# A change to a kernel

A Trainium2 kernel in raw Bass. Each change is traced through the code before it is run; then its result is given, and at the end why.

## The inputs

From the reference program:

~~~python
kernel_name = 'mk_conv_seq_d2_conv_nchw256_r4_4a30dc'
~~~

The reference program's inputs, by name, type and shape:

~~~text
x: float32 [8, 64, 32, 32]
L0_conv_ln1_scale: float32 [64]
L0_conv_ln1_bias: float32 [64]
L0_conv_w_qkv: float32 [64, 192]
L0_conv_b_qkv: float32 [192]
L0_conv_w_proj: float32 [64, 64]
L0_conv_b_proj: float32 [64]
L0_conv_rel_bias_table: float32 [225, 8]
L0_conv_ln2_scale: float32 [64]
L0_conv_ln2_bias: float32 [64]
L0_conv_w_mlp1: float32 [64, 256]
L0_conv_b_mlp1: float32 [256]
L0_conv_w_mlp2: float32 [256, 64]
L0_conv_b_mlp2: float32 [64]
L1_conv_pw1_w: float32 [64, 64]
L1_conv_pw1_b: float32 [64]
L1_conv_fc1_w: float32 [128, 64]
L1_conv_fc1_b: float32 [128]
L1_conv_fc2_w: float32 [64, 128]
L1_conv_fc2_b: float32 [64]
L1_conv_off_w: float32 [6, 64]
L1_conv_off_b: float32 [6]
L1_conv_dw3: float32 [64, 1, 3, 3]
L1_conv_dw5: float32 [64, 1, 5, 5]
L1_conv_dw7: float32 [64, 1, 7, 7]
L1_conv_pw_w: float32 [64, 192]
L1_conv_pw_b: float32 [64]
~~~

## The kernel

This version passes the check below. Parts that the changes do not touch are left out, as marked.

~~~python
import numpy as np
import concourse.bass as bass
from concourse import mybir
from contextlib import ExitStack
B, C, H, W = 8, 64, 32, 32
WS, NH, HD = 8, 8, 8
NB4 = B // 2
PIX = H * W
COLS = NB4 * PIX
G = 512
NG = COLS // G
NW = G // (WS * WS)
T = WS * WS
HIDDEN = 4 * C
KS = C // 2
KERNELS = (3, 5, 7)
TAP = 7
PAD = TAP // 2
PATCH = WS * (2 * WS - 1)
PITCH = W // 2 + 2
PLANE = PITCH * (H + 2 * PAD) // 2 + 1
STREAM = 2 * (PLANE + PITCH) - 1
IMAGE = 3 * STREAM
NIMAGE = 3
SHIFTS = 128 // KS
NKT = (TAP + 1) // SHIFTS * TAP
NTAP = NKT
# ... lines 28 to 35 left out
SPAN = (H // 2 - 1) * PITCH + W // 2
SHIFTED = 2 * PITCH + 3 + SPAN
GATES = ((0, 1), (1, 1), (2, NB4 - 2))
# ... lines 39 to 50 left out
        for block, shift in enumerate(SHIFT_OF):
# ... lines 52 to 76 left out
def _columns(sizes):
    at, n = {}, 0
    for name, size in sizes.items():
        at[name] = (n, n + size)
# ... lines 81 to 87 left out
def conv_seq_kernel(nc, d, out):
    F32, F32R = mybir.dt.float32, mybir.dt.float32r
    ALU, ACT, AX = mybir.AluOpType, mybir.ActivationFunctionType, mybir.AxisListType
    ctx = ExitStack()
    with ctx:
        attention_memory = ExitStack()
        def sb(name, shape, dt=F32, stack=ctx):
            return stack.enter_context(nc.sbuf_tensor(name, shape, dt))
        def sem(name):
            return ctx.enter_context(nc.semaphore(name))
# ... lines 98 to 108 left out
        vec = weight("vec")
        proj_w = weight("proj_w")
        mlp2_w = weight("mlp2_w").rearrange("p (f c) -> p f c", f=2)
        pw1_w, fc1_w, fc2_w, off_w = (weight(n) for n in ("pw1_w", "fc1_w", "fc2_w", "off_w"))
        fuse_w = weight("fuse_w").rearrange("p (m c) -> p m c", c=C)
# ... lines 114 to 120 left out
        mlp1_bias = sb("mlp1_bias", [128, 2])
        eps = sb("eps", [128, 1])
        square_logvar = sb("square_logvar", [128, 2, G])
        square, logvar = square_logvar[:, 0, :], square_logvar[:, 1, :]
        square_logvar2 = sb("square_logvar2", [128, 2, G])
        square2, logvar2 = square_logvar2[:, 0, :], square_logvar2[:, 1, :]
# ... lines 127 to 133 stand in the diff
            return sb(name, shape, dt, attention_memory)
        q_heads = at("q_heads", [128, 2, NH, NW // 2, 2, T], F32R)
        k_blocks = at("k_blocks", [128, 2, 2, 2, NW // 2, 2 * T], F32R)
        k_heads = at("k_heads", [128, NH, G], F32R)
        q_blocks = at("q_blocks", [128, 2, NW, 2 * T], F32R)
        probs = at("probs", [128, NW, NH * T])
# ... lines 140 to 156 left out
        attention_memory.close()
        images = sb("images", [128, NIMAGE, 2, IMAGE], F32R)
        shifted = sb("shifted", [128, 2, 2, 3, SHIFTED], F32R)
        conv_w0 = sb("conv_w0", [128, 2, NTILE, 2 * C], F32R)
# ... lines 161 to 173 stand in the diff
        tap_w = tap_memory[:, 0:3 * B * NTAP].rearrange("p (m b t) -> p m b t", m=3, b=B)
        ones = tap_memory[:, 3 * B * NTAP:]
        def gate_memory(space, nb):
# ... lines 177 to 183 stand in the diff
                a0 += size
            return out
        gates = tuple(gate_memory(m[:], nb) for m, (_, nb) in zip((gate0_memory, gate1_memory, gate2_memory), GATES))
        psum = ctx.enter_context(nc.psum_tensor("psum", [128, 8, 512], F32))
        NORM, MISC0, MISC1, MAX0, PROB0, PV = 0, 1, 2, 3, 5, 7
        VAR2_LAST = 2
        S = {n: sem(n) for n in (
            "zeroed", "k_blocks_zeroed", "k_blocks_set", "q_blocks_set", "k_heads_set", "q_heads_set0", "q_heads_set1", "v_set", "eps_set", "center_in", "consts_in", "x_first", "x_in0", "x_in1", "x_in2", "x_in3", "qkv_in", "raw_in", "weights_in", "rel_in0", "rel_in1",
            "pe_qkv_bias", "dv_qkv_bias", "qkv_ready", "pe_biases", "weights_ready", "dv_rel_flipped", "dv_rel_high", "dv_rel_low", "dv_center", "dv_scaled", "dv_high",
            "x_high", "ac_x1", "gauge_in0", "gauge_in1", "dv_gauge", "dv_rel_whole", "key_rows_set", "x_low", "square_low", "x1_low", "square2_low", "dv_whole2", "dv_high2",
# ... lines 194 to 205 stand in the diff
        def stripe(t, s):
            return t[:, s * (G // 2):(s + 1) * (G // 2)].rearrange("p (w a b) -> p w a b", a=WS, b=WS)
        def image_rows(part, b4, half, stream, planes):
            first = stream * STREAM + (half * 8 + 1) * PITCH + 1
            step = PLANE + PITCH
            rows = images[:, b4 % NIMAGE, part, first:first + (planes - 1) * step + 8 * PITCH - 2]
            return bass.AP(rows.tensor, rows.offset, [list(rows.ap[0]), [step, planes], [PITCH, 8], [1, W // 2]])
        def columns(part, b4, half):
            return image_rows(part, b4, half, ODD, 4)
        def pair_columns(part, b4, half):
# ... lines 216 to 235 stand in the diff
        def max_bank(w):
            return psum[:, MAX_BANKS[w % len(MAX_BANKS)], :]
        def low_part(engine, whole, high, low):
            return engine.tensor_tensor(low, whole, high.bitcast(F32), ALU.subtract)
# ... lines 240 to 243 left out
        def low_of_x1(engine, c):
            engine.wait_ge(S["ac_x1"], c + 1)
            low_part(engine, x1[:, bass.ds(c * G, G)], parts[:, 0, :], parts[:, 1, :]).then_inc(S["x1_low"], 1)
# ... lines 247 to 287 left out
        def _(sp):
            def load_x(b4, columns, done):
                for bh in range(2):
                    sp.dma_start(x[bh * C:(bh + 1) * C, b4 * PIX + columns.start:b4 * PIX + columns.stop],
                                 d["x"][bh * NB4 + b4, :, columns]).then_inc(done, 16)
# ... lines 293 to 296 left out
            def load_bias(n, name):
                src = bass.AP(d[name].tensor, d[name].offset, [[side * NH, WS], [NH, WS], [1, run]])
                for half in range(2):
                    rows = rel_raw[half * T:(half + 1) * T, n, :, :]
                    sp.dma_start(rows.rearrange("p f h -> p (f h)")[:, 0:run], src).then_inc(S[f"rel_in{n}"], 16)
# ... lines 302 to 342 left out
            def copy_images(b4, bh):
                sp.wait_ge(S["po_images"], NBORDER + 2 * b4 + 2)
# ... lines 345 to 356 left out
            def move_low(u, bh, moves):
                sp.wait_ge(S["low_weights"], u + 1)
                move(bh, 1, moves, "lo_in")
            def store(b4, bh):
                sp.wait_ge(S["dv_result"], 2 * b4 + bh + 1)
                sp.dma_start(out[bass.ds(bh * NB4 + b4, 1), :, :].rearrange("b c f -> (b c) f"),
                             x2[bh * C:(bh + 1) * C, bass.ds(b4 * PIX, PIX)]).then_inc(S["out_done"], 16)
# ... lines 364 to 369 left out
            for i in range(NB4 - 1):
                for bh in range(2):
                    sp.wait_ge(S["pe_conv"], 2 * i + bh + 1)
# ... lines 373 to 379 left out
        def _(pool):
            pool.memset(k_blocks[:, :, :, 1].bitcast(F32).rearrange("p h s w t -> p (h s) (w t)"), 0.0).then_inc(S["k_blocks_zeroed"], 1)
            pool.memset(gaps[:], 0.0).then_inc(S["zeroed"], 1)
# ... lines 383 to 414 left out
            def step(g, nxt, far, after, prev, par):
# ... lines 416 to 454 left out
            def low_image(n, b4, half):
# ... lines 456 to 458 left out
                pool.tensor_tensor(pair_columns(1, b4, half), by_rows(pair_sums[:, half, :]),
                                   pair_columns(0, b4, half).bitcast(F32), ALU.subtract).then_inc(S["po_images"], 1)
# ... lines 461 to 465 left out
            pool.wait_ge(S["pe_mlp1"], 4 * NG)
# ... lines 467 to 470 left out
        def _(act):
            act.dma_start(consts[:, 0:NFIRST], d["consts"][:, 0:NFIRST]).then_inc(S["center_in"], 16)
            act.dma_start(vec, d["weights"][:, 0:_WAT["vec"][1]]).then_inc(S["qkv_in"], 16)
# ... lines 474 to 481 left out
            act.activation(v_blocks[:].rearrange("p a (b c) -> p (a b) c", c=32),
                           const("sum_columns").unsqueeze(1).to_broadcast([128, 2 * NW * NH, 32]), ACT.Copy).then_inc(S["v_set"], 1)
# ... lines 484 to 491 left out
            def inverse_deviation(n):
                act.wait_ge(S["pe_var"], n + 1)
                act.activation(logvar, psum[:, MISC0, :], ACT.Ln, bias=eps[:, 0:1]).then_inc(S["ac_log"], 1)
                act.wait_ge(S["ac_log"], n + 1)
                act.activation(rstd[:], logvar, ACT.Exp, scale=-0.5).then_inc(S["ac_rstd"], 1)
            def evacuate_k(n, par):
# ... lines 498 to 503 left out
                act.activation(k_parts[:, par, :, 0, :], halves(psum[:, MISC1, :]), ACT.Identity, bias=qkv_bias[:, 1:2]).then_inc(S["ac_k_high"], 1)
            def evacuate_q(n, par):
# ... lines 506 to 511 left out
                act.activation(q_parts[:, par, :, 0, :], by_window(psum[:, MISC0, :]), ACT.Identity, bias=q_bias[:, 0:1]).then_inc(S["ac_q_high"], 1)
# ... lines 513 to 529 left out
            def evacuate_projection(c):
                act.wait_ge(S["pe_proj"], c + 1)
                act.activation(projected[:], psum[:, MISC1, :], ACT.Identity, bias=proj_bias[:, 0:1]).then_inc(S["ac_proj"], 1)
            def high_of_x1(c):
                act.wait_ge(S["dv_x1"], c + 1)
                act.copy(parts[:, 0, :], x1[:, bass.ds(c * G, G)]).then_inc(S["ac_x1"], 1)
# ... lines 536 to 539 left out
            def inverse_deviation2(c):
                act.wait_ge(S["pe_var2"], c + 1)
                act.activation(logvar2, psum[:, VAR2_LAST if isinstance(c, int) and c == NG - 1 else MISC0, :], ACT.Ln, bias=eps[:, 0:1]).then_inc(S["ac_log2"], 1)
# ... lines 543 to 546 left out
            def step(g, nxt, far, after, prev, par):
# ... lines 548 to 581 left out
            act.dma_start(weights[:, _WAT["vec"][1]:], d["weights"][:, _WAT["vec"][1]:]).then_inc(S["weights_in"], 16)
# ... lines 583 to 622 left out
            def gelu(n, par, blocks=range(4)):
                for m in blocks:
                    act.wait_ge(S["pe_mlp1"], 4 * n + m + 1)
                    act.activation(hidden[:, par, m, :], psum[:, HIDDEN0 + m, :], ACT.Gelu,
                                   bias=mlp1_bias[:, m % 2:m % 2 + 1]).then_inc(S["ac_gelu"], 1)
            def relu(n, b4, half):
                act.wait_ge(S["pe_pw1"], n + 1)
                act.wait_ge(S["po_images"], n + NBORDER - 1)
# ... lines 631 to 637 stand in the diff
                mem, n = gates[k], 2 * GATES[k][1]
                act.wait_ge(S["gate_dve"], k * GATE_STEPS + 5)
                act.activation(mem["score_tanh"][0:n], mem["score_row"][0:n], ACT.Tanh, scale=0.5).then_inc(S["gate_act"], 1)
                act.wait_ge(S["gate_dve"], k * GATE_STEPS + 6)
                act.activation(mem["offset"], mem["offset"], ACT.Tanh).then_inc(S["gate_act"], 1)
                act.wait_ge(S["gate_act"], k * GATE_ACT + 2)
                act.activation(mem["gain"], mem["offset"], ACT.Tanh, scale=0.5).then_inc(S["gate_act"], 1)
                act.activation(mem["shift"], mem["offset"], ACT.Tanh).then_inc(S["gate_act"], 1)
            def even_high(u, bh):
                act.wait_ge(S["dv_whole"], u + 1)
                if not (isinstance(u, int) and u < 2):
                    act.wait_ge(S["pe_conv"], u - 1)
                act.copy(conv_w[bh][:, 0, :, 0:C], whole_w[:, bh].rearrange("p h t c -> p (h t) c")).then_inc(S["ac_high"], 1)
# ... lines 651 to 656 left out
            def odd_low(u, bh):
                act.wait_ge(S["low_weights"], u + 1)
# ... lines 659 to 661 left out
                even_high(u, bh)
                odd_high(u, bh)
                odd_low(u, bh)
            def keep_shared(u, bh):
# ... lines 666 to 676 stand in the diff
            evacuate_projection(NG - 1)
            gelu(1, 1, range(2, 4))
            high_of_x1(NG - 1)
            gelu(2, 0, range(0, 2))
# ... lines 681 to 691 stand in the diff
            gelu(5, 1)
# ... lines 693 to 700 stand in the diff
            gate(1)
            even_high(1, 1)
            odd_high(1, 1, range(1))
            relu(7, 3, 1)
# ... lines 705 to 716 left out
        def _(pe):
# ... lines 718 to 721 left out
            def centered(n):
# ... lines 723 to 725 left out
                if not (isinstance(n, int) and n < 4):
                    pe.wait_ge(S["dv_whole2"], n - 3)
# ... lines 728 to 771 left out
            def scores(g, w):
# ... lines 773 to 783 left out
                bank = psum[:, PROB0 + w % 2, :]
# ... lines 785 to 790 left out
            def weighted_values(g, quad, par, nxt=None):
# ... lines 792 to 797 left out
                for p in range(4):
                    for hh in range(2):
                        for j in range(4):
                            w, head = 4 * quad + p, 4 * hh + j
                            at = (w * NH + head) * 32
# ... lines 803 to 810 left out
            def centered2(c):
# ... lines 812 to 814 left out
                else:
                    pe.wait_ge(S["dv_whole2"], c)
                over_channels(NORM, 0).then_inc(S["pe_xc2"], 1)
            def variance2(c):
                pe.wait_ge(S["square2_low"], c + 1)
                bank = MISC0
                if isinstance(c, int) and c == NG - 1:
                    pe.wait_ge(S["ac_proj"], NG)
                    bank = VAR2_LAST
# ... lines 824 to 828 left out
                over_channels(bank, 1).then_inc(S["pe_var2"], 1)
            def step(g, nxt, far, prev, par):
# ... lines 831 to 904 left out
            def mlp1(n, blocks=range(4)):
                pe.wait_ge(S["dv_normed2"], 2 * n + 2)
                for m in blocks:
                    bh, f = m // 2, m % 2
                    if n > 0:
                        pe.wait_ge(S["ac_gelu"], 4 * n + m - 3)
                    for part in range(2):
                        ins = pe.matmul(psum[:, HIDDEN0 + m, :], mlp1_w[:, part, f * 128:(f + 1) * 128],
                                        normed2[:, bh, bass.ds(n * G, G)], start=part == 0, stop=part == 1)
# ... lines 914 to 939 stand in the diff
                pe.matmul(psum[:, GATE, 8:8 + 6 * n], ones, mem["off_products"].rearrange("p b t -> p (b t)"), start=True, stop=True)
                pe.matmul(psum[:, GATE, 0:n], fc1_w, gaps[:, 0, 2 * GATES[k][0]:2 * GATES[k][0] + n], start=True,
                          stop=True).then_inc(S["gate_pe"], 1)
            def gate_scores(k):
                mem, n = gates[k], 2 * GATES[k][1]
                pe.wait_ge(S["gate_dve"], k * GATE_STEPS + 4)
                pe.matmul(psum[0:n, GATE, 64:64 + C], mem["fc1_out"], fc2_w, start=True, stop=True).then_inc(S["gate_pe"], 1)
            def gate_spread(k):
                mem, n = gates[k], 2 * GATES[k][1]
                a = _AT["batch_of_row"][0]
                pe.wait_ge(S["gate_dve"], k * GATE_STEPS + 11)
                pe.matmul(psum[:, GATE, 128:128 + n * C], ones[0:n, :], mem["diag"][0:n], start=True, stop=True)
                pe.matmul(psum[:, GATE, 0:n], mem["score_rep"][0:n], consts[0:n, a:a + n], start=True, stop=True).then_inc(S["gate_pe"], 1)
# ... lines 953 to 956 left out
            mlp2(0, 0)
            mlp1(2)
            centered2(NG - 1)
            mlp2(1, 1)
            variance2(NG - 1)
# ... lines 962 to 988 stand in the diff
                for i, (h, (slot, column)) in enumerate((h, tile) for h in range(NKT // TAP) for tile in tiles):
                    first = h * (SHIFTS // 2) * PITCH + column
                    for part in range(2 - w_part):
                        ins = pe.matmul(psum[:, CONV[bh][g], 0:SPAN], conv_w[bh][:, w_part, h * NSLOT + slot, :], shifted[:, bh, part, stream, first:first + SPAN],
                                        start=i == 0 and w_part + part == 0, stop=i == last and w_part == 1)
                return ins
            def high_weights_in(b4, bh):
                u = 2 * b4 + bh
                if isinstance(b4, int) and b4 == 0:
                    pe.wait_ge(S["po_no_row"], bh + 1)
                    pe.wait_ge(S[f"hi_in{bh}"], 32)
                    pe.wait_ge(S["ac_odd_high"], bh + 1)
                    if bh == 0:
                        pe.wait_ge(S["ac_gelu"], 4 * NG)
# ... lines 1003 to 1009 stand in the diff
                pe.wait_ge(S[f"shift_in{bh}"], 16 * SHIFTS * (b4 + 1))
            def low_passes(b4, bh):
                u = 2 * b4 + bh
                if not (isinstance(b4, int) and b4 == 0):
                    pe.wait_ge(S["ac_odd"], u - 1)
                pe.wait_ge(S[f"lo_in{bh}"], 32 * b4 + 48)
                passes(bh, 1, 0).then_inc(S["pe_shared"], 1)
                passes(bh, 1, 1)
                passes(bh, 1, 2).then_inc(S["pe_conv"], 1)
            def high_passes(b4, bh):
                high_weights_in(b4, bh)
                for g in range(3):
                    passes(bh, 0, g)
# ... lines 1023 to 1031 stand in the diff
            passes(1, 0, 1)
            gate_means(2)
            passes(1, 0, 2)
            gate_scores(2)
            low_passes(0, 1)
            high_passes(1, 0)
            gate_spread(2)
            low_passes(1, 0)
            high_passes(1, 1)
            low_passes(1, 1)
            with pe.Fori(2, NB4) as b4:
                for bh in range(2):
# ... lines 1044 to 1046 left out
        def _(dve):
# ... lines 1048 to 1062 left out
            dve.tensor_tensor(qkv_bias[:], psum[:, PV, 0:3], vec[:, 4:7], ALU.add).then_inc(S["dv_qkv_bias"], 1)
            dve.wait_ge(S["dv_qkv_bias"], 1)
            dve.tensor_scalar(q_bias[:], qkv_bias[:, 0:1], SCALE, None, ALU.mult).then_inc(S["qkv_ready"], 1)
            def other_weights():
                dve.wait_ge(S["raw_in"], 16)
                dve.wait_ge(S["pe_biases"], 1)
                dve.tensor_scalar(mlp1_raw, mlp1_raw, vec[:, 2:3], None, ALU.mult).then_inc(S["dv_scaled"], 1)
# ... lines 1070 to 1074 left out
                dve.tensor_tensor(proj_bias[:], psum[:, PV, 5:6], vec[:, 7:8], ALU.add).then_inc(S["weights_ready"], 1)
# ... lines 1076 to 1093 left out
            def keys_bias():
                dve.wait_ge(S["rel_in0"], 32)
                rows = patches(0)
# ... lines 1097 to 1107 left out
            def normalise(n):
                dve.wait_ge(S["ac_rstd"], n + 1)
                dve.tensor_tensor(normed[:], psum[:, NORM, :], rstd[:], ALU.mult).then_inc(S["dv_normed"], 1)
            def k_low(n, par):
                dve.wait_ge(S["ac_k_high"], n + 1)
                dve.scalar_tensor_tensor(k_parts[:, par, :, 1, :], halves(psum[:, MISC1, :]), qkv_bias[:, 1:2],
                                         k_parts[:, par, :, 0, :].bitcast(F32), ALU.add, ALU.subtract).then_inc(S["dv_k_low"], 1)
            def q_low(n, par):
                dve.wait_ge(S["ac_q_high"], n + 1)
                dve.scalar_tensor_tensor(q_parts[:, par, :, 1, :], by_window(psum[:, MISC0, :]), q_bias[:, 0:1],
                                         q_parts[:, par, :, 0, :].bitcast(F32), ALU.add, ALU.subtract).then_inc(S["dv_q_low"], 1)
            def take_maximum(n, w):
                dve.wait_ge(S["pe_max"], NW * n + w + 1)
                dve.tensor_reduce(maxima[:].rearrange("p (s h w) -> p s w h", s=2, h=NH)[:, w // (NW // 2), w % (NW // 2), :], max_bank(w).rearrange("p (h t) -> p h t", t=T),
                                  AX.X, ALU.max).then_inc(S["dv_max"], 1)
# ... lines 1123 to 1133 left out
            def divide_by_sums(g, quad):
# ... lines 1135 to 1139 left out
                for hh in range(2):
                    mine = slice(hh * blocks, (hh + 1) * blocks)
# ... lines 1142 to 1147 left out
            def add_residual(c):
                dve.wait_ge(S["ac_proj"], c + 1)
                for s in range(2):
                    ins = dve.tensor_tensor(x_view(c, s), stripe(projected, s), x_view(c, s), ALU.add)
                ins.then_inc(S["dv_x1"], 1)
            def normalise2(c):
                dve.wait_ge(S["ac_rstd2"], c + 1)
                dve.tensor_tensor(rstd2[:], psum[:, NORM, :], rstd2[:], ALU.mult).then_inc(S["dv_whole2"], 1)
# ... lines 1156 to 1162 stand in the diff
                    r = slice(bh * C, (bh + 1) * C)
                    ins = dve.tensor_copy(normed2[r, bh, bass.ds(c * G, G)], rstd2[r, :])
                ins.then_inc(S["dv_high2"], 1)
            def low_of_normed2(c, bh):
# ... lines 1167 to 1170 left out
            def step(g, nxt, far, prev, older, par):
# ... lines 1172 to 1225 left out
            add_mlp(0)
            low_of_square2(dve, NG - 1)
            for bh in range(2):
                low_of_normed2(NG - 2, bh)
# ... lines 1230 to 1236 stand in the diff
            def step_done(k, n):
                dve.wait_ge(S["gate_dve"], k * GATE_STEPS + n)
# ... lines 1239 to 1256 stand in the diff
                dve.tensor_tensor(mem["off_products"], gaps[:, 1, 2 * b0:2 * (b0 + nb)].unsqueeze(2).to_broadcast(full),
                                  off_w.unsqueeze(1).to_broadcast(full), ALU.mult).then_inc(S["gate_dve"], 1)
            def gate_hidden(k):
                mem, n = gates[k], 2 * GATES[k][1]
                dve.wait_ge(S["gate_pe"], k * GATE_PE + 1)
                dve.tensor_scalar(mem["fc1_out"], psum[:, GATE, 0:n], vec[:, 13:14], 0.0, ALU.add, ALU.max).then_inc(S["gate_dve"], 1)
            def gate_scores(k):
                mem, n = gates[k], 2 * GATES[k][1]
                row = mem["score_row"][0:n]
                dve.wait_ge(S["gate_pe"], k * GATE_PE + 2)
                dve.tensor_tensor(row, psum[0:n, GATE, 64:64 + C], fc2_bias[0:n], ALU.add).then_inc(S["gate_dve"], 1)
                dve.tensor_tensor(mem["offset"], psum[:, GATE, 8:8 + 6 * n].rearrange("p (b t) -> p b t", t=6),
                                  off_bias.unsqueeze(1).to_broadcast([128, n, 6]), ALU.add).then_inc(S["gate_dve"], 1)
            def gate_spread(k):
                mem, n = gates[k], 2 * GATES[k][1]
                row, tanh, below = (mem[m][0:n] for m in ("score_row", "score_tanh", "below"))
                a = _AT["batch_of_row"][0]
                step_done(k, 6)
                dve.tensor_scalar(below, row, 0.0, None, ALU.min).then_inc(S["gate_dve"], 1)
                dve.wait_ge(S["gate_act"], k * GATE_ACT + 1)
                dve.tensor_scalar(tanh, tanh, 0.5, 0.5, ALU.mult, ALU.add).then_inc(S["gate_dve"], 1)
                step_done(k, 8)
                dve.scalar_tensor_tensor(row, tanh, 0.5, below, ALU.max, ALU.add).then_inc(S["gate_dve"], 1)
                step_done(k, 9)
                dve.tensor_copy(mem["score_rep"][0:n], row[:, 0:KS].unsqueeze(1).to_broadcast([n, SHIFTS, KS])).then_inc(S["gate_dve"], 1)
                dve.tensor_tensor(mem["diag"][0:n], row.unsqueeze(1).to_broadcast([n, n, C]),
                                  consts[0:n, a:a + n].unsqueeze(2).to_broadcast([n, n, C]), ALU.mult).then_inc(S["gate_dve"], 1)
            def gate_mask(k):
                mem, n = gates[k], 2 * GATES[k][1]
                greater, equal = mem["greater"], mem["equal"]
                dve.wait_ge(S["gate_pe"], k * GATE_PE + 3)
                dve.tensor_copy(mem["score_col"], psum[:, GATE, 0:n]).then_inc(S["gate_dve"], 1)
# ... lines 1289 to 1291 left out
                dve.tensor_tensor(equal, every, col, ALU.is_equal).then_inc(S["gate_dve"], 1)
                dve.tensor_tensor(greater, every, col, ALU.is_gt)
                step_done(k, 13)
                dve.tensor_tensor(equal, equal, const("earlier").unsqueeze(1).to_broadcast([128, n, C]), ALU.mult).then_inc(S["gate_dve"], 1)
                step_done(k, 14)
                dve.tensor_tensor(greater, greater, equal, ALU.add).then_inc(S["gate_dve"], 1)
                step_done(k, 15)
                dve.tensor_reduce(mem["rank"], greater, AX.X, ALU.add).then_inc(S["gate_dve"], 1)
                step_done(k, 16)
                dve.tensor_scalar(mem["rank"], mem["rank"], float(KS), None, ALU.is_lt).then_inc(S["gate_dve"], 1)
            def gate_taps(k):
                mem, n = gates[k], 2 * GATES[k][1]
                mine = tap_w[:, :, 2 * GATES[k][0]:2 * GATES[k][0] + n, :]
                dve.wait_ge(S["gate_act"], k * GATE_ACT + 4)
                dve.tensor_scalar(mem["gain"], mem["gain"], 0.5, 1.5, ALU.mult, ALU.add).then_inc(S["gate_dve"], 1)
# ... lines 1307 to 1309 left out
                dve.tensor_tensor(mine, taps.unsqueeze(2).to_broadcast(full), by_kernel(mem["gain"], 0), ALU.mult
                                  ).then_inc(S["gate_dve"], 1)
                dve.tensor_tensor(mem["live"], const("valid").rearrange("p (m t) -> p m t", t=NTAP).unsqueeze(2).to_broadcast(full),
                                  mem["rank"].unsqueeze(1).unsqueeze(3).to_broadcast(full), ALU.mult).then_inc(S["gate_dve"], 1)
                step_done(k, 19)
                dve.tensor_tensor(mine, mine, by_kernel(mem["shift"], 1), ALU.add).then_inc(S["gate_dve"], 1)
                step_done(k, 21)
# ... lines 1317 to 1334 stand in the diff
                dve.tensor_tensor(w[:, :, 7:11, :].rearrange("p h (i j) c -> p h i (j c)", j=2), even, odd, ALU.subtract
                                  ).then_inc(S["dv_product"], 1)
                dve.wait_ge(S["dv_product"], 4 * u + 4)
                dve.tensor_tensor(w[:, :, 5:7, :], w[:, :, 5:7, :], w[:, :, 4:5, :].to_broadcast([128, 2, 2, C]), ALU.subtract
                                  ).then_inc(S["dv_whole"], 1)
            def whole_weights(b4, bh):
                products(b4, bh)
                add_products(b4, bh)
# ... lines 1343 to 1396 stand in the diff
            gate_taps(1)
            pool_image(7, 3, 1)
# ... lines 1399 to 1411 stand in the diff
            gate_taps(2)
# ... lines 1413 to 1424 stand in the diff
    packed = np.zeros((128, n), np.float32)
    for name, blocks in parts.items():
        for row, column, v in blocks:
            v = v.reshape(len(v), -1)
            packed[row:row + v.shape[0], at[name][0] + column:at[name][0] + column + v.shape[1]] = v
    return packed
def _layout(inputs):
# ... lines 1432 to 1449 left out
    vec = [(r, 0, by_channel) for r in halves] + [(hh * 64 + bh * 32, 4, qk_bias[hh]) for hh in range(2) for bh in range(2)] + [(0, 11, a[L0 + "b_mlp1"].reshape(2, 128).T), (0, 13, a[L1 + "fc1_b"].reshape(128, 1))]
# ... lines 1451 to 1488 left out
~~~

## The check

Each version is built for the chip and then run in the instruction-level simulator with its race detector on. The run must end, and the outputs must be finite and agree with the reference within bounds. A version can fail by a data race, a semaphore race, a deadlock, NaN or inf, wrong values, a read of memory that it has not written, or a refusal by the build. The simulator fills memory that was never written with NaN and refuses most reads of bytes that still belong to an earlier tile.

## Change 1, to the kernel above

~~~diff
--- before.py
+++ after.py
@@ -127,7 +127,7 @@
         relu_out = square_logvar
         maxima = sb("maxima", [128, NW * NH])
         gauge = sb("gauge", [128, 2, 2 * T], F32R)
-        h_sum = sb("h_sum", [128, NG])
+        x_sum = sb("x_sum", [128, NG])
         r_sum = sb("r_sum", [128, NG])
         gaps = sb("gaps", [128, 2, B])
         def at(name, shape, dt=F32):
@@ -161,13 +161,12 @@
         small = sb("small", [128, 2 * NH * G + 8 * G + NH * G + 4 * G + NW * NH * T - 2 * NIMAGE * IMAGE - 12 * SHIFTED - 4 * NTILE * C])
         hidden = sb("hidden", [128, 2, 4, G])
         gate0_memory = sb("gate0_memory", [128, 896])
-        product5 = sb("product5", [128, 2, 5, C])
-        product3 = sb("product3", [128, 2, 3, C])
+        spare = sb("spare", [128, 2048 - H * PITCH + PIX // 2])
         gate1_memory = sb("gate1_memory", [128, 896])
         tap_memory = sb("tap_memory", [128, 3 * B * NTAP + 128])
         pair_sums = sb("pair_sums", [128, 2, G // 2])
         whole_w = sb("whole_w", [128, 2, NKT // TAP, NSLOT, C])
-        shared = sb("shared", [128, PIX // 2])
+        shared = sb("shared", [128, 2, H // 2 * PITCH])
         conv_w1 = sb("conv_w1", [128, 2, NTILE, 2 * C], F32R)
         gate2_memory = sb("gate2_memory", [128, 1408])
         conv_w = (conv_w0, conv_w1)
@@ -177,7 +176,7 @@
             n, a0, out = 2 * nb, 0, {}
             for name, shape in (("off_products", (n, 6)), ("greater", (n, C)), ("equal", (n, C)), ("diag", (n, C)),
                                 ("score_rep", (SHIFTS, KS)), ("live", (3, n, NTAP)), ("score_row", (C,)), ("score_tanh", (C,)), ("below", (C,)), ("offset", (n, 6)),
-                                ("gain", (n, 6)), ("shift", (n, 6)), ("pooled", (2, nb)), ("fc1_out", (n,)), ("score_col", (n,)), ("rank", (n,))):
+                                ("gain", (n, 6)), ("shift", (n, 6)), ("pooled", (nb,)), ("fc1_out", (n,)), ("score_col", (n,)), ("rank", (n,))):
                 size = int(np.prod(shape))
                 dims = " ".join("abc"[:len(shape)])
                 out[name] = space[:, a0:a0 + size].rearrange(f"p ({dims}) -> p {dims}", **dict(zip("abc", shape)))
@@ -194,12 +193,12 @@
             "pe_xc", "pe_var", "pe_q", "pe_k", "pe_v", "pe_max", "pe_maxt", "pe_scores", "pe_pv", "pe_proj", "pe_xc2", "pe_var2",
             "ac_sq", "ac_log", "ac_rstd", "ac_q_high", "ac_k_high", "ac_v", "ac_probs", "ac_proj", "ac_sq2", "ac_log2", "ac_rstd2",
             "dv_normed", "dv_k_low", "dv_q_low", "k_heads_in", "q_blocked", "q_blocks_in", "k_blocks_in0", "k_blocks_in1", "q_heads_in0", "q_heads_in1", "dv_max", "dv_turned", "dv_inv", "dv_ratios", "dv_att", "dv_x1", "dv_normed2",
-            "pe_mlp1", "pe_mlp2", "pe_pw1", "ac_gelu", "ac_relu", "dv_x2", "dv_hsum",
-            "po_images", "dv_pairs", "pe_shared", "dv_shared", "ac_shared", "hi_in0", "hi_in1", "lo_in0", "lo_in1",
+            "pe_mlp1", "pe_mlp2", "pe_pw1", "ac_gelu", "ac_relu", "dv_x2",
+            "po_images", "dv_pairs", "pe_shared", "pe_sums", "dv_shared", "ac_shared", "hi_in0", "hi_in1", "lo_in0", "lo_in1",
             "gate_dve", "gate_pe", "gate_act", "dv_product", "dv_whole", "po_no_row", "ac_high", "ac_odd", "ac_odd_high", "low_weights", "dv_odd",
             "shift_in0", "shift_in1", "pe_conv", "dv_result", "out_done")}
         HIDDEN0, MLP, PW1, GATE = 3, 1, (7, 2), 0
-        CONV = ((3, 4, 5), (1, 6, 7))
+        CONV = ((3, 4, 5), (6, 1, 2))
         def x_view(g, s):
             base = g * G + s * (G // 2)
             return x[:, bass.ds(base, G // 2)].rearrange("p (a w b) -> p w a b", a=WS, b=WS)
@@ -216,20 +215,22 @@
             return image_rows(part, b4, half, PAIRS, 2)
         def by_rows(t):
             return t.rearrange("p (v y k) -> p v y k", y=8, k=W // 2)
-        def sub_rows(t):
-            return t[:, 0:H // 2 * PITCH].rearrange("p (y k) -> p y k", k=PITCH)[:, :, 0:W // 2]
         def taps_window(w, m):
             return w[:, :, TAP - KERNELS[m]:TAP, :]
-        def factors(b4, bh, m):
-            shape = [128, NKT // TAP, KERNELS[m], C]
-            tap = tap_w[:, m, bass.ds(2 * b4 + bh, 1), :]
-            tap = tap.rearrange("p b (h x) -> p (b h) x", x=TAP)[:, :, TAP - KERNELS[m]:]
-            return tap.unsqueeze(3).to_broadcast(shape), fuse_w[:, m, :].unsqueeze(1).unsqueeze(1).to_broadcast(shape)
+        def factors(b4, bh):
+            shape = [128, NKT // TAP, TAP, C]
+            tap = tap_w[:, 2, bass.ds(2 * b4 + bh, 1), :].rearrange("p b (h x) -> p (b h) x", x=TAP)
+            return tap.unsqueeze(3).to_broadcast(shape), fuse_w[:, 2, :].unsqueeze(1).unsqueeze(1).to_broadcast(shape)
         ODD_ROWS = ((64, 0, 64, 0, 0, NTILE), (32, 64, 32, 0, 0, NTILE), (0, 96, 32, NSLOT, 0, NSLOT))
         def odd_rows(bh, part, move):
             to, of, n, t0, f0, size = ODD_ROWS[move]
             return (conv_w[bh][to:to + n, part, t0:t0 + size, C:], conv_w[bh][of:of + n, part, f0:f0 + size, 0:C])
         GATE_STEPS, GATE_PE, GATE_ACT = 22, 3, 4
+        MEANS = 48
+        def pointwise_bank(n):
+            return PW1[0] if n == 0 or n % 2 else PW1[1]
+        def mlp_bank(n):
+            return MLP if n < NG - 1 else HIDDEN0 + 2
         MAX_BANKS = (MAX0, MAX0 + 1, MISC1)
         def maxima_bank(s):
             return psum[0:32, MAX0, 0:128] if s else psum[0:32, PV, 256:384]
@@ -631,7 +632,7 @@
                 if n == 2 * NIMAGE:
                     act.wait_ge(S["shift_in0"], 16 * SHIFTS)
                     act.wait_ge(S["shift_in1"], 16 * SHIFTS)
-                bank = psum[:, PW1[half], :]
+                bank = psum[:, pointwise_bank(n), :]
                 act.activation(relu_out[:, half, :], bank, ACT.Relu, bias=vec[:, 9:10], accum_out=r_sum[:, n:n + 1])
                 act.activation(columns(0, b4, half), by_rows(bank), ACT.Relu, bias=vec[:, 9:10]).then_inc(S["ac_relu"], 1)
             def gate(k):
@@ -666,11 +667,8 @@
                 act.wait_ge(S["pe_shared"], u + 1)
                 if not (isinstance(u, int) and u < 2):
                     act.wait_ge(S["dv_shared"], u - 1)
-                mine = shared[bh * C:(bh + 1) * C, :].rearrange("p (y v k) -> p y v k", v=2, k=W // 2)
-                for parity in range(2):
-                    r = slice(parity * C, (parity + 1) * C)
-                    ins = act.activation(mine[:, :, parity, :], sub_rows(psum[r, CONV[bh][0], :]), ACT.Identity, bias=vec[r, 10:11])
-                ins.then_inc(S["ac_shared"], 1)
+                act.activation(shared[:, bh, 0:SPAN], psum[:, CONV[bh][0], 0:SPAN], ACT.Identity, bias=vec[:, 10:11]
+                               ).then_inc(S["ac_shared"], 1)
             gelu(0, 0)
             act.wait_ge(S["pe_pv"], 2 * NG)
             gelu(1, 1, range(0, 2))
@@ -681,11 +679,11 @@
             square_of_centered2(NG - 1)
             gelu(2, 0, range(2, 4))
             relu(0, 0, 0)
+            gelu(3, 1)
+            relu(1, 0, 1)
             load_tables(LN_AND_EXP)
             inverse_deviation2(NG - 1)
             load_tables(GELU)
-            relu(1, 0, 1)
-            gelu(3, 1)
             gelu(4, 0)
             gate(0)
             relu(2, 1, 0)
@@ -693,8 +691,8 @@
             relu(3, 1, 1)
             gelu(6, 0)
             relu(4, 2, 0)
+            gelu(7, 1)
             even_high(0, 0)
-            gelu(7, 1)
             odd_high(0, 0, range(1))
             relu(5, 2, 1)
             relu(6, 3, 0)
@@ -914,26 +912,35 @@
                     ins.then_inc(S["pe_mlp1"], 1)
             def mlp2(n, par):
                 pe.wait_ge(S["ac_log2"], NG - 1)
-                if n > 0:
+                if n == NG - 1:
+                    pe.wait_ge(S["ac_gelu"], 4 * NG)
+                elif n > 0:
                     pe.wait_ge(S["dv_x2"], n)
                 for f in range(2):
                     for bh in range(2):
                         if f == 0:
                             pe.wait_ge(S["ac_gelu"], 4 * n + 2 * bh + 2)
-                        ins = pe.matmul(psum[bh * C:(bh + 1) * C, MLP, :], mlp2_w[:, f, :], hidden[:, par, 2 * bh + f, :],
+                        ins = pe.matmul(psum[bh * C:(bh + 1) * C, mlp_bank(n), :], mlp2_w[:, f, :], hidden[:, par, 2 * bh + f, :],
                                         start=f == 0, stop=f == 1)
                 ins.then_inc(S["pe_mlp2"], 1)
             def pointwise1(n, half):
                 pe.wait_ge(S["dv_x2"], n + 1)
                 if n == 1:
+                    pe.wait_ge(S["ac_relu"], 1)
+                if n == 2:
                     pe.wait_ge(S["ac_log2"], NG)
-                if n > 1:
+                if n > 2:
                     pe.wait_ge(S["ac_relu"], n - 1)
-                    pe.wait_ge(S["dv_hsum"], n - 1)
                 pixels = x2[:, bass.ds(n * G, G)].rearrange("p (y v k q) -> p q v y k", v=2, q=2, k=W // 2)
                 for q in range(2):
-                    ins = pe.matmul(psum[:, PW1[half], q * G // 2:(q + 1) * G // 2], pw1_w, pixels[:, q], start=True, stop=True)
+                    ins = pe.matmul(psum[:, pointwise_bank(n), q * G // 2:(q + 1) * G // 2], pw1_w, pixels[:, q], start=True, stop=True)
                 ins.then_inc(S["pe_pw1"], 1)
+            def gate_sums(k):
+                b0, nb = GATES[k]
+                pe.wait_ge(S["dv_x2"], 2 * (b0 + nb))
+                for half in range(2):
+                    ins = pe.matmul(psum[:, GATE, MEANS:MEANS + nb], pw1_w, x_sum[:, 2 * b0 + half:2 * (b0 + nb):2], start=half == 0, stop=half == 1)
+                ins.then_inc(S["pe_sums"], 1)
             def gate_means(k):
                 mem, n = gates[k], 2 * GATES[k][1]
                 pe.wait_ge(S["gate_dve"], k * GATE_STEPS + 3)
@@ -962,27 +969,29 @@
             pointwise1(0, 0)
             mlp1(3)
             pointwise1(1, 1)
+            gate_sums(0)
             mlp2(2, 0)
             mlp1(4)
+            mlp2(3, 1)
+            pointwise1(2, 0)
             gate_means(0)
-            pointwise1(2, 0)
+            mlp1(5, range(0, 2))
             gate_scores(0)
-            mlp2(3, 1)
-            mlp1(5, range(0, 2))
-            gate_spread(0)
             mlp1(5, range(2, 4))
             pointwise1(3, 1)
+            gate_sums(1)
+            gate_spread(0)
             mlp2(4, 0)
             mlp1(6)
             pointwise1(4, 0)
             mlp2(5, 1)
             mlp1(7)
             pointwise1(5, 1)
+            mlp2(6, 0)
             gate_means(1)
-            mlp2(6, 0)
+            mlp2(7, 1)
             pointwise1(6, 0)
             gate_scores(1)
-            mlp2(7, 1)
             def passes(bh, w_part, g):
                 stream, tiles = SUBFILTERS[g]
                 last = NKT // TAP * len(tiles) - 1
@@ -1003,7 +1012,6 @@
                     else:
                         pe.wait_ge(S["dv_x2"], NG)
                         pe.wait_ge(S["ac_relu"], NG - 1)
-                        pe.wait_ge(S["dv_hsum"], NG - 1)
                 else:
                     pe.wait_ge(S["ac_odd_high"], u + 1)
                     pe.wait_ge(S["dv_result"], u - 1)
@@ -1023,9 +1031,10 @@
             high_weights_in(0, 0)
             passes(0, 0, 0)
             passes(0, 0, 1)
+            pointwise1(7, 1)
+            gate_sums(2)
+            passes(0, 0, 2)
             gate_spread(1)
-            pointwise1(7, 1)
-            passes(0, 0, 2)
             low_passes(0, 0)
             high_weights_in(0, 1)
             passes(1, 0, 0)
@@ -1156,7 +1165,7 @@
             def add_mlp(n):
                 dve.wait_ge(S["pe_mlp2"], n + 1)
                 mine = x2[:, bass.ds(n * G, G)]
-                dve.scalar_tensor_tensor(mine, psum[:, MLP, :], vec[:, 8:9], mine, ALU.add, ALU.add).then_inc(S["dv_x2"], 1)
+                dve.scalar_tensor_tensor(mine, psum[:, mlp_bank(n), :], vec[:, 8:9], mine, ALU.add, ALU.add, x_sum[:, n:n + 1]).then_inc(S["dv_x2"], 1)
             def high_of_normed2(c):
                 dve.wait_ge(S["dv_whole2"], c + 1)
                 for bh in range(2):
@@ -1230,7 +1239,6 @@
             add_mlp(1)
             def pool_image(n, b4, half):
                 dve.wait_ge(S["ac_relu"], n + 1)
-                dve.tensor_reduce(h_sum[:, bass.ds(n, 1)], psum[:, PW1[half], :], AX.X, ALU.add).then_inc(S["dv_hsum"], 1)
                 odd, even = (relu_out[:, half, q * G // 2:(q + 1) * G // 2] for q in range(2))
                 dve.tensor_tensor(pair_sums[:, half, :], odd, even, ALU.add)
                 dve.tensor_tensor(pair_columns(0, b4, half), by_rows(odd), by_rows(even), ALU.add).then_inc(S["dv_pairs"], 1)
@@ -1239,18 +1247,16 @@
             def gate_means(k):
                 mem, (b0, nb) = gates[k], GATES[k]
                 dve.wait_ge(S["zeroed"], NZERO)
-                dve.wait_ge(S["dv_hsum"], 2 * (b0 + nb))
+                dve.wait_ge(S["pe_sums"], k + 1)
                 dve.wait_ge(S["ac_relu"], 2 * (b0 + nb))
-                for i, sums in enumerate((h_sum, r_sum)):
-                    ins = dve.tensor_reduce(mem["pooled"][:, i, :], sums[:, 2 * b0:2 * (b0 + nb)].rearrange("p (b s) -> p b s", s=2),
-                                            AX.X, ALU.add)
-                ins.then_inc(S["gate_dve"], 1)
+                dve.tensor_reduce(mem["pooled"], r_sum[:, 2 * b0:2 * (b0 + nb)].rearrange("p (b s) -> p b s", s=2),
+                                  AX.X, ALU.add).then_inc(S["gate_dve"], 1)
                 step_done(k, 1)
                 for bh in range(2):
                     r = slice(bh * C, (bh + 1) * C)
                     at = slice(2 * b0 + bh, 2 * (b0 + nb), 2)
-                    dve.tensor_scalar(gaps[r, 1, at], mem["pooled"][r, 1, :], 1.0 / PIX, None, ALU.mult)
-                    ins = dve.tensor_scalar(gaps[r, 0, at], mem["pooled"][r, 0, :], 1.0 / PIX, vec[r, 9:10], ALU.mult, ALU.add)
+                    dve.tensor_scalar(gaps[r, 1, at], mem["pooled"][r, :], 1.0 / PIX, None, ALU.mult)
+                    ins = dve.tensor_scalar(gaps[r, 0, at], psum[r, GATE, MEANS:MEANS + nb], 1.0 / PIX, vec[r, 9:10], ALU.mult, ALU.add)
                 ins.then_inc(S["gate_dve"], 1)
                 step_done(k, 2)
                 full = [128, 2 * nb, 6]
@@ -1317,18 +1323,18 @@
                 dve.tensor_tensor(mine, mine, mem["live"], ALU.mult).then_inc(S["gate_dve"], 1)
                 step_done(k, 22)
             def products(b4, bh):
-                dve.tensor_tensor(taps_window(whole_w[:, bh], 2), *factors(b4, bh, 2), ALU.mult)
-                dve.tensor_tensor(product5[:], *factors(b4, bh, 1), ALU.mult)
-                dve.tensor_tensor(product3[:], *factors(b4, bh, 0), ALU.mult).then_inc(S["dv_product"], 1)
+                dve.tensor_tensor(taps_window(whole_w[:, bh], 2), *factors(b4, bh), ALU.mult).then_inc(S["dv_product"], 1)
             def add_products(b4, bh):
                 u = 2 * b4 + bh
                 w = whole_w[:, bh]
-                dve.wait_ge(S["dv_product"], 4 * u + 1)
-                window = taps_window(w, 1)
-                dve.tensor_tensor(window, window, product5[:], ALU.add).then_inc(S["dv_product"], 1)
-                dve.wait_ge(S["dv_product"], 4 * u + 2)
-                window = taps_window(w, 0)
-                dve.tensor_tensor(window, window, product3[:], ALU.add).then_inc(S["dv_product"], 1)
+                for step, m in enumerate((1, 0)):
+                    dve.wait_ge(S["dv_product"], 4 * u + 1 + step)
+                    for h in range(NKT // TAP):
+                        for slot in range(TAP - KERNELS[m], TAP):
+                            tile = w[:, h, slot, :]
+                            tap = tap_w[:, m, bass.ds(2 * b4 + bh, 1), h * TAP + slot]
+                            ins = dve.scalar_tensor_tensor(tile, fuse_w[:, m, :], tap, tile, ALU.mult, ALU.add)
+                    ins.then_inc(S["dv_product"], 1)
                 dve.wait_ge(S["dv_product"], 4 * u + 3)
                 even = w[:, :, 0:10, :].rearrange("p h (i j) c -> p h i (j c)", j=5)[:, :, :, 0:2 * C]
                 odd = w[:, :, 2:4, :].rearrange("p h j c -> p h (j c)").unsqueeze(2).to_broadcast([128, 2, 2, 2 * C])
@@ -1343,54 +1349,52 @@
             def low_weights(b4, bh):
                 dve.wait_ge(S["ac_high"], 2 * b4 + bh + 1)
                 low_part(dve, whole_w[:, bh].rearrange("p h t c -> p (h t) c"), conv_w[bh][:, 0, :, 0:C], conv_w[bh][:, 1, :, 0:C]).then_inc(S["low_weights"], 1)
-            def add_shared(b4, bh):
+            def result(b4, bh):
                 u = 2 * b4 + bh
                 dve.wait_ge(S["ac_shared"], u + 1)
-                r = slice(bh * C, (bh + 1) * C)
-                image = x2[r, bass.ds(b4 * PIX, PIX)].rearrange("p (n q) -> p n q", q=2)
-                dve.tensor_tensor(image, image, shared[r, :].unsqueeze(2).to_broadcast([C, PIX // 2, 2]), ALU.add).then_inc(S["dv_shared"], 1)
-            def result(b4, bh):
-                u = 2 * b4 + bh
+                dve.wait_ge(S["pe_conv"], u + 1)
+                rows = lambda t: t.rearrange("p q (y k) -> p q y k", k=PITCH)[:, :, :, 0:W // 2]
+                made = rows(psum[:, CONV[bh][1]:CONV[bh][1] + 2, 0:H // 2 * PITCH])
+                dve.tensor_tensor(made, made, rows(shared[:, bh:bh + 1, :]).to_broadcast([128, 2, H // 2, W // 2]), ALU.add
+                                  ).then_inc(S["dv_shared"], 1)
                 dve.wait_ge(S["dv_shared"], u + 1)
-                dve.wait_ge(S["pe_conv"], u + 1)
                 r = slice(bh * C, (bh + 1) * C)
                 image = x2[r, bass.ds(b4 * PIX, PIX)].rearrange("p (y v k q) -> p v q y k", v=2, q=2, k=W // 2)
                 for parity in range(2):
                     line = image[:, parity]
-                    made = psum[parity * C:(parity + 1) * C, CONV[bh][1]:CONV[bh][1] + 2, 0:H // 2 * PITCH]
-                    ins = dve.tensor_tensor(line, made.rearrange("p q (y k) -> p q y k", k=PITCH)[:, :, :, 0:W // 2], line, ALU.add)
+                    ins = dve.tensor_tensor(line, made[parity * C:(parity + 1) * C], line, ALU.add)
                 ins.then_inc(S["dv_result"], 1)
             pool_image(0, 0, 0)
+            add_mlp(2)
+            pool_image(1, 0, 1)
             normalise2(NG - 1)
+            gate_means(0)
+            add_mlp(3)
             high_of_normed2(NG - 1)
+            gate_hidden(0)
             for bh in range(2):
                 low_of_normed2(NG - 1, bh)
-            pool_image(1, 0, 1)
-            gate_means(0)
-            add_mlp(2)
-            gate_hidden(0)
             gate_scores(0)
             gate_spread(0)
-            add_mlp(3)
             pool_image(2, 1, 0)
             gate_mask(0)
+            add_mlp(4)
             gate_taps(0)
-            add_mlp(4)
             pool_image(3, 1, 1)
             products(0, 0)
+            add_mlp(5)
             add_products(0, 0)
-            add_mlp(5)
+            gate_means(1)
             pool_image(4, 2, 0)
-            gate_means(1)
+            add_mlp(6)
+            low_weights(0, 0)
+            gate_hidden(1)
+            add_mlp(7)
             products(0, 1)
-            add_mlp(6)
-            gate_hidden(1)
-            low_weights(0, 0)
-            add_products(0, 1)
-            pool_image(5, 2, 1)
             gate_scores(1)
             gate_spread(1)
-            add_mlp(7)
+            pool_image(5, 2, 1)
+            add_products(0, 1)
             pool_image(6, 3, 0)
             low_weights(0, 1)
             gate_mask(1)
@@ -1399,13 +1403,11 @@
             gate_means(2)
             whole_weights(1, 0)
             gate_hidden(2)
-            add_shared(0, 0)
             result(0, 0)
             low_weights(1, 0)
             whole_weights(1, 1)
             gate_scores(2)
             gate_spread(2)
-            add_shared(0, 1)
             result(0, 1)
             low_weights(1, 1)
             gate_mask(2)
@@ -1413,12 +1415,9 @@
             for b4 in range(2, NB4):
                 for bh in range(2):
                     whole_weights(b4, bh)
-                    add_shared(b4 - 1, bh)
                     result(b4 - 1, bh)
                     low_weights(b4, bh)
-            add_shared(NB4 - 1, 0)
             result(NB4 - 1, 0)
-            add_shared(NB4 - 1, 1)
             result(NB4 - 1, 1)
 def _pack(sizes, parts):
     at, n = _columns(sizes)
~~~

### Trace

1. Hunks in order.
- h_sum is renamed x_sum.
- product5 and product3 give way to `spare`; `shared` becomes [128, 2, 288].
- `pooled` shrinks to (nb,).
- Semaphore dv_hsum goes and pe_sums arrives. CONV[1] becomes (6, 1, 2).
- `sub_rows` goes and `factors` loses m. MEANS=48, pointwise_bank and mlp_bank are new.
- relu reads pointwise_bank(n).
- keep_shared becomes one activation over 128 partitions.
- ACT order: gelu(3) and relu(1) now precede inverse_deviation2(7); gelu(7) precedes even_high(0,0).
- PE: mlp2 and pointwise1 get new banks and waits; gate_sums(k) writes GATE columns 48 onward; the order changes.
- DVE: add_mlp gains an accumulator output x_sum. pool_image loses its PSUM reduce. gate_means reads PSUM. add_products uses fused multiply-adds. add_shared is merged into result. The order changes.

2. Space. The removed 640 + 384 + 512 = 1536 floats become spare 2048 - 576 + 512 = 1984 plus shared 576, or 2560. Growth is 1024 floats, 4096 bytes per partition. Allocations in lines 114 to 120 and 140 to 156 are left out, so the total cannot be formed.

3. Pointwise banks. n=0,1,3,5,7 use bank 7; n=2,4,6 use bank 2. pointwise1(1) has `pe.wait_ge(S["ac_relu"], 1)`, so relu(0) has left bank 7. pointwise1(2) waits `ac_log2` at NG, which frees VAR2_LAST (bank 2). For n=3 the wait is ac_relu 2 (relu(1) has left bank 7); n=4 waits 3 (relu(2) has left bank 2); n=7 waits 6 (relu(5) has left bank 7). The old h_sum read of the bank is gone, so dv_hsum leaves nothing unprotected there.

4. MLP bank. n=0 to 6 use bank 1 behind `dv_x2` n. n=7 uses bank 5, which holds hidden block m=2, and waits `ac_gelu` 32, so every gelu has read it. Conv group (0,0,2) also writes bank 5. It follows pointwise1(7), whose `dv_x2` 8 wait means add_mlp(7) has read bank 5. Closed.

5. Conv result. SPAN = 15*18 + 16 = 286. shared[:, bh, 0:286] is written, and the view reads at most 15*18 + 15 = 285. `made` covers banks 4,5 or 1,2, adjacent in each case. The in-place add has one PSUM input and one SBUF input, so it respects the rule in the Trainium skill's PSUM page that a VectorE instruction takes at most one tensor from PSUM; the output is fp32. Its waits are ac_shared u+1 and pe_conv u+1, and the second add waits dv_shared u+1. Reuse of shared waits dv_shared u-1, and the steady-state conv banks wait dv_result u-1. Closed.

6. x_sum and gate_sums operands. add_mlp(n) writes x_sum column n. gate_sums(0) reads columns 0 and 1 after `pe.wait_ge(S["dv_x2"], 2 * (b0 + nb))`, that is 2. gate_sums(2) waits 8 for columns 4 to 7, two columns per half. Output is psum[:, 0, 48:49] or 48:50. The mean is linear in x, so pw1 applied to x sums gives the old h_sum before bias. Writers precede readers.

7. What else lives in bank 0 when gate_sums(0) runs? `NORM` is 0 and `GATE` is 0. centered2(7) ends in `over_channels(NORM, 0).then_inc(S["pe_xc2"], 1)`. The last read of that result is normalise2(7): `dve.tensor_tensor(rstd2[:], psum[:, NORM, :], rstd2[:], ALU.mult)`, over all 512 columns, column 48 included.

PE order: centered2(7), mlp2(1), variance2(7), pointwise1(0), mlp1(3), pointwise1(1), gate_sums(0).
DVE order: add_mlp(1), pool_image(0), add_mlp(2), pool_image(1), normalise2(7).

8. Does a wait hold gate_sums(0) behind normalise2(7)? Its own wait is dv_x2 >= 2, met by add_mlp(1), four positions before normalise2(7). pointwise1(1) waits dv_x2 2 and ac_relu 1. mlp1(3) waits dv_normed2 8 (slices 0 to 3) and earlier gelus. variance2(7) waits square2_low 8 and ac_proj 8. None needs dv_whole2 8, which normalise2(7) raises.

The reverse: normalise2(7) waits `ac_rstd2` 8, from inverse_deviation2(7), which on ACT stands after relu(1), which waits pe_pw1 2. That increment is on pointwise1(1), ahead of gate_sums(0), so it does not cover gate_sums(0). The first DVE wait on `pe_sums` is in gate_means(0), after normalise2(7). Neither direction is ordered.

9. Consequence. gate_sums(0) can start as soon as pointwise1(1) has issued, while normalise2(7) still needs relu(1), one table load, Ln and Exp. So column 48 of the centred slice is likely overwritten by the sum before it is read: `start=half == 0` overwrites, and the second half accumulates. Under other timing the write meets the read in the same bank. The old code wrote GATE first in gate_means(0), behind gate_dve 3, which DVE raises after normalise2(7). The new writer lacks that order.

10. ACT's square_of_centered2(7) also reads the centred result, but precedes relu(0) on ACT; ac_relu 1 covers it for the new write.

11. A second place: gate_sums(1). It waits dv_x2 4, from add_mlp(3). After add_mlp(3), DVE runs gate_hidden(0) and then gate_scores(0), which read psum[:, GATE, ...]. PE issues gate_scores(0), mlp1(5, 2:4), pointwise1(3) and gate_sums(1) with no wait on gate_dve 5 or 6 in between; gate_spread(0), with its wait of 11, comes after. So a PE write to bank 0 columns 48:49 can meet DVE reads at columns 8 to 19 and 64 to 127. The Trainium skill's PSUM page says that two engines on one bank and quadrant collide even on disjoint columns. This one is possible, not certain.

12. Deadlock. gate_means(0) on DVE needs pe_sums 1 and ac_relu 2, both reachable. PE gate_means(0) needs gate_dve 3. gate(0) on ACT needs gate_dve 5, from PE gate_scores(0) behind mlp1(5, 0:2), whose gelu waits are 17 and 18, met by gelu(4) before gate(0). mlp2(7) waits ac_gelu 32, and gelu(7) stands before even_high(0,0) on ACT. No cycle appears.

13. add_products: 5 and 3 slots per h, each tile in place with the scalar tap [128,1]. Slots within a step are disjoint, and steps wait dv_product 4u+1, 4u+2 and 4u+3. Counts still total 4u+4.

14. Ranking. The unordered pair gate_sums(0) write and normalise2(7) read on bank 0, column 48, comes first and holds on every schedule, since no wait links them. The bank meeting in step 11 is later. Wrong values would follow from the first, but the race detector should meet the unordered access itself first. The forecast is a data race in PSUM.

Verdict before the run: it fails with a data race (chance of passing: 5 in 100).

### Result

The version failed with a data race.

~~~text
PsumBankConflict: PSUM bank conflict (core 0): PE WRITE(psum) and the earlier DVE READ(psum) both use PSUM bank 0, partitions 0-31, and nothing orders them: the earlier instruction is DVE instruction #287 and engine PE is only synchronized with DVE instructions through #283.
Prior Instruction I-4169 : DVE TensorTensor out=[dt.float32@gate0_memory_set+800:[[896, 128], [1, 12]]] in=[dt.float32@psum_set+8:[[4096, 128], [1, 12]], dt.float32@weights_set+598:[[902, 128], [0, 2], [1, 6]]] op=AluOpType.add  update:S[gate_dve]++1
Current Instruction I-3053 :  PE Matmult wait:S[dv_x2]>=4 out=[dt.float32@psum_set+48:[[4096, 128], [1, 1]]] in=[dt.float32@x_sum_set+2:[[8, 128], [2, 1]], dt.float32@weights_set+272:[[902, 128], [1, 128]]] start_tensor_calc=True stop_tensor_calc=False tile_size=(128, 128) tile_position=(0, 0) 
~~~

## Trying a fix

Step 11 found it: DVE #287 is gate_scores(0)'s offset add, while gate_sums(1) is covered only through #283. gate_sums(2) repeats the slip. For step 7's clobber, add_mlp(2) needs mlp2(2), so gate_sums(0) must move below it: a dv_whole2 wait in place deadlocks.

~~~diff
--- before.py
+++ after.py
@@ -939,4 +939,8 @@
                 b0, nb = GATES[k]
                 pe.wait_ge(S["dv_x2"], 2 * (b0 + nb))
+                if k == 0:
+                    pe.wait_ge(S["dv_whole2"], NG)
+                else:
+                    pe.wait_ge(S["gate_dve"], (k - 1) * GATE_STEPS + 6)
                 for half in range(2):
                     ins = pe.matmul(psum[:, GATE, MEANS:MEANS + nb], pw1_w, x_sum[:, 2 * b0 + half:2 * (b0 + nb):2], start=half == 0, stop=half == 1)
@@ -970,9 +974,9 @@
             mlp1(3)
             pointwise1(1, 1)
-            gate_sums(0)
             mlp2(2, 0)
             mlp1(4)
             mlp2(3, 1)
             pointwise1(2, 0)
+            gate_sums(0)
             gate_means(0)
             mlp1(5, range(0, 2))
~~~

Waits of 6 and 28 follow the last bank 0 reads that precede gate_sums(1) and gate_sums(2). gate_sums(0) now follows mlp2(2) and pointwise1(2), so normalise2(7) can run first, and DVE asks for pe_sums only afterwards. No cycle shows: the producers of counts 6 and 28 all stand earlier on PE. A pass is likely; the remaining risk is an unrelated fault in left-out lines or the reordered convolution. Chance of passing: 85 in 100.

The patched version passed the check.

The build completes, and the check finds no race, deadlock or wrong value; the patched version was not run on a chip. The counts 6 and 28 of `gate_dve` are raised on DVE, not on PE: what stands earlier on PE are the matmuls in `gate_scores(0)` and `gate_scores(1)` that those DVE instructions wait for. It cures the fault. The wait of 6 and the move of `gate_sums(0)` were not tested apart. Given up: `gate_sums(0)` may no longer run before mlp2(2, 0), and passes(0, 0, 2) now stands behind `gate_dve` 28. No further printed place needs mending.

## Why change 1 failed

The rule is in the Trainium skill's PSUM page: two engines may not use one bank and quadrant at once, even on disjoint columns. Before the change, the next PE write to `GATE` after `gate_scores(k)` was in `gate_spread(k)`, behind `pe.wait_ge(S["gate_dve"], k * GATE_STEPS + 11)`. The change puts `gate_sums(k + 1)` ahead of that wait for k = 0 and 1, and its own `dv_x2` wait does not cover the DVE reads in `gate_scores(k)`.

The second fault has another rule: `start=True` overwrites, so order alone does not help if the write comes before the last read. By the page a chip whose two accesses overlap raises PSUM_COLLISION and mostly gives the reader wrong data, so a chip is at risk too.

The trace in hindsight. The forecast of a data race was right but rested on a wrong leading cause; step 11, ranked second, named the reported pair. Step 8's "Neither direction is ordered" is false: DVE's add_mlp(2) waits `pe_mlp2` 3, raised by mlp2(2, 0), which PE issues after gate_sums(0), and add_mlp(2) precedes normalise2(7). Step 9's "Under other timing the write meets the read" is false for the same reason: the write always comes first. Step 14's "no wait links them" is false too, and so is its claim that the race detector should meet that pair first. That pair is an ordered overwrite of column 48, a likely wrong value (not run alone); the patched version cures it with `pe.wait_ge(S["dv_whole2"], NG)` and the move behind mlp2(2, 0). Step 2 left the space total open; this build ran.

To carry over. When a new PE write joins a PSUM bank already shared in time, list every read and write of that bank by other engines in the quadrants that it writes, and follow waits through intermediate instructions in both directions before calling a pair unordered.
